# A change to a kernel

A Trainium2 kernel in raw Bass. Each change is traced through the code before it is run; then its result is given, and at the end why.

## The inputs

From the reference program:

~~~python
kernel_name = 'mk_vit_tower_postln_d2_tok_img256_r4_8ef08d'
~~~

The reference program's inputs, by name, type and shape:

~~~text
x: float32 [64, 1, 84, 84]
L0_tok_W: float32 [7, 64]
L0_tok_b: float32 [64]
L0_attn_Q: float32 [64, 64]
L0_attn_K: float32 [64, 64]
L0_attn_V: float32 [64, 64]
L0_ffn_Wr: float32 [64, 8]
L0_ffn_br: float32 [8]
L0_ffn_W1: float32 [8, 64, 64]
L0_ffn_b1: float32 [8, 64]
L0_ffn_g1: float32 [8, 64]
L0_ffn_be1: float32 [8, 64]
L0_ffn_m1: float32 [8, 64]
L0_ffn_v1: float32 [8, 64]
L0_ffn_W2: float32 [8, 64, 64]
L0_ffn_b2: float32 [8, 64]
L0_ffn_g2: float32 [8, 64]
L0_ffn_be2: float32 [8, 64]
L0_ffn_m2: float32 [8, 64]
L0_ffn_v2: float32 [8, 64]
L0_ffn_Wo: float32 [8, 64, 64]
L0_ffn_bo: float32 [8, 64]
L1_attn_E: float32 [64, 256]
L1_attn_Dx: float32 [256, 64]
L1_attn_Dy: float32 [256, 64]
L1_ffn_W_gat: float32 [64, 16]
L1_ffn_att_src: float32 [4, 4]
L1_ffn_att_dst: float32 [4, 4]
L1_ffn_b_gat: float32 [16]
L1_ffn_ln_gamma: float32 [16]
L1_ffn_ln_beta: float32 [16]
L1_ffn_W1: float32 [4, 64, 128]
L1_ffn_b1: float32 [4, 128]
L1_ffn_W2: float32 [4, 128, 64]
L1_ffn_b2: float32 [4, 64]
L1_ffn_edge_index: int32 [2, 262144]
~~~

## The kernel

This version passes the check below. Parts that the changes do not touch are left out, as marked.

~~~python
from contextlib import ExitStack
import numpy as np
import concourse.bass as bass
from concourse import mybir
ALU = mybir.AluOpType
ACT = mybir.ActivationFunctionType
F32 = mybir.dt.float32
BF16 = mybir.dt.bfloat16
I32 = mybir.dt.int32
AX_X = mybir.AxisListType.X
B, IMG = 64, 84
T, D = 64, 64
NTOK = B * T
P = 128
NC = NTOK // P
TILE = 512
NT = NTOK // TILE
CPT = TILE // P
EXP0, NPAIR = 8, 4
NSTATE, NH2 = 256, 2
EXP1, HID1 = 4, 128
HEADS = 4
# ... lines 23 to 26 left out
FAR = NTOK - 1
# ... lines 28 to 39 left out
PART = 256
ROW = 24
# ... lines 42 to 61 left out
def shape_constants():
# ... lines 63 to 72 left out
    pick = np.zeros((EXP0, NPAIR, P))
# ... lines 74 to 88 left out
    def __init__(self, eng, sem, base=0):
        self.eng, self.sem, self.base, self.n = eng, sem, base, 0
    def then(self, ins):
        self.mark(ins)
        self.wait()
# ... lines 94 to 99 left out
    def mark(self, ins):
        ins.then_inc(self.sem, 1)
        self.n += 1
        return self.n
# ... lines 104 to 107 left out
    st = ExitStack()
    st.sb = lambda name, shape, dt=F32: st.enter_context(nc.sbuf_tensor(name, shape, dt))
    st.sem = lambda name: new_semaphore(nc, G, name)
    return st
def new_semaphore(nc, G, name):
    G.semaphores.append(nc.alloc_semaphore(name=name))
# ... lines 114 to 118 left out
    G.semaphores = []
LG = 4
LC = NC // LG
class LayerNorm:
    def __init__(self, st, name, x, out, sq, xc=None):
# ... lines 124 to 144 left out
    def normalise(self, dve):
        own = self.steps
        for g in range(LG):
            c = slice(g * LC, (g + 1) * LC)
            dve.wait_ge(self.squared, g + 1)
            dve.tensor_reduce(self.var[:, c], self.sq[:, c, :], AX_X, ALU.add).then_inc(self.var_ready, 1)
# ... lines 151 to 157 left out
    def scalar(self, act, eps):
        for g in range(LG):
            c = slice(g * LC, (g + 1) * LC)
            act.wait_ge(self.centred, g + 1)
            act.activation(self.sq[:, c, :], self.x[:, c, :], ACT.Square).then_inc(self.squared, 1)
        act.wait_ge(self.var_ready, LG)
        act.activation(self.var[:, :], self.var[:, :], ACT.Sqrt, bias=eps, scale=1.0 / D).then_inc(self.std_ready, 1)
class ToFeatures:
    def __init__(self, st, name, src, dst, ready, ready_per_group):
        self.src, self.dst, self.ready, self.per = src, dst, ready, ready_per_group
        self.turned = st.sem(name + "_turned")
        self.kept_act = st.sem(name + "_kept_by_act")
        self.kept_dve = st.sem(name + "_kept_by_dve")
    def tensor(self, pe, G):
        for k in range(NT):
            if self.per:
                pe.wait_ge(self.ready, k * CPT // LC + 1)
# ... lines 175 to 177 left out
    def scalar(self, act, G):
        for k in range(0, NT, 2):
            act.wait_ge(self.turned, k + 1)
            act.copy(self.dst[:, k * TILE:(k + 1) * TILE], G.bank[k][0:D, :]).then_inc(self.kept_act, 1)
    def vector(self, dve, G):
        for k in range(1, NT, 2):
            dve.wait_ge(self.turned, k + 1)
            dve.tensor_copy(self.dst[:, k * TILE:(k + 1) * TILE], G.bank[k][0:D, :]).then_inc(self.kept_dve, 1)
    def wait(self, eng):
        eng.wait_ge(self.kept_act, NT // 2)
        eng.wait_ge(self.kept_dve, NT // 2)
def tokens_and_counts(nc, G, A):
    with stage(nc, G) as st:
        X = st.sb("images", [IMG, B, IMG])
# ... lines 192 to 221 left out
        e_in, c_in, own = st.sem("edges_in"), st.sem("hist_consts_in"), st.sem("counts_dve_steps")
# ... lines 223 to 230 left out
        with nc.Block() as block:
            @block.sync
            def _(sp):
                sp.dma_start(e_i[:, 0, :], ev[0]).then_inc(e_in, 16)
                sp.dma_start(e_i[:, 1, :], ev[1]).then_inc(e_in, 16)
                sp.dma_start(rows[:, :], A["c_rows"]).then_inc(par_in, 16)
                for i in range(0, 4, 2):
                    sp.dma_start(X[:, 16 * i:16 * i + 16, :], xv[:, 16 * i:16 * i + 16, :]).then_inc(img_in[i], 16)
                sp.dma_start(par[:, :], A["c_hi_parity"]).then_inc(c_in, 16)
                sp.dma_start(half[:, :], A["c_hi_half"]).then_inc(c_in, 16)
                sp.dma_start(G.ident[:, :], A["c_ident"]).then_inc(c_in, 16)
            @block.scalar
            def _(act):
# ... lines 244 to 246 left out
                for i in range(1, 4, 2):
                    act.dma_start(X[:, 16 * i:16 * i + 16, :], xv[:, 16 * i:16 * i + 16, :]).then_inc(img_in[i], 16)
                act.wait_ge(e_in, 32)
                act.copy(srcf[:, :], e_i[:, 0, :]).then_inc(float_s, 1)
                act.copy(dstf[:, :], e_i[:, 1, :]).then_inc(float_s, 1)
                act.wait_ge(lo_ready, 1)
                act.copy(lo[:, :], e_i[:, 1, :]).then_inc(float_s, 1)
                act.wait_ge(key_ready, 1)
                act.activation(G.keys[:, CAND:CAND + EW], srcf[:, :], ACT.Copy, bias=-1.0).then_inc(float_s, 1)
                for k in range(4):
                    act.wait_ge(wj_mm, k + 1)
                    act.copy(Wj[:, 8 * k:8 * k + 8, :], G.bank[4 + k][0:IMG, :]).then_inc(wj_kept, 1)
# ... lines 259 to 319 left out
            def _(dve):
                o = Steps(dve, own)
                dve.memset(zero[:, :], 0.0).then_inc(zero_s, 1)
                dve.wait_ge(e_in, 32)
# ... lines 324 to 335 left out
                dve.tensor_reduce(near_n[:, :], tmp[:, :], AX_X, ALU.add).then_inc(near_s, 1)
# ... lines 337 to 388 left out
def attention0_and_sort(nc, G, A):
    with stage(nc, G) as st:
# ... lines 391 to 394 left out
        Z = st.sb("z", [D, NTOK])
        HV = st.sb("h_and_v", [P, NC, 2 * D])
        other = st.sb("other_image", [P, P])
        S = st.sb("scores", [P, NC, P])
# ... lines 399 to 408 left out
        s_mm, s_max, s_neg, s_exp = st.sem("scores_mm"), st.sem("scores_max"), st.sem("scores_neg"), st.sem("probs")
# ... lines 410 to 420 left out
        ones = st.sb("ones_bf", [P, P], BF16)
# ... lines 422 to 446 left out
        rank_mm, read_s, sum_mm = st.sem("rank_mm"), st.sem("ranks_read"), st.sem("totals_mm")
        idx_s, scat, free = st.sem("slot_index_ready"), st.sem("slots_written"), st.sem("slot_buffers_free")
        cnt_s, cmax_s, seen = st.sem("bin_counted"), st.sem("bin_max_ready"), st.sem("slot_index_seen")
        left_s, lmax_s, seen_pe, seen_dve = (st.sem("left_ready"), st.sem("left_max_ready"), st.sem("ranks_read_seen"),
# ... lines 451 to 454 left out
        with nc.Block() as block:
            @block.gpsimd
            def _(pool):
# ... lines 458 to 464 left out
                with pool.Fori(0, n) as b:
                    pool.wait_ge(idx_s, b + 1)
                    pool.sem_inc(seen, 1)
# ... lines 468 to 487 left out
            def _(pe):
# ... lines 489 to 491 left out
                for k in range(NT):
                    pe.matmul(G.bank[k][0:D, :], GT[:, :], G.hT[:, k * TILE:(k + 1) * TILE],
                              start=True, stop=True).then_inc(z_mm, 1)
# ... lines 495 to 512 stand in the diff
                for k in range(4):
                    pe.wait_ge(t_act, 2 * k + 2)
# ... lines 515 to 526 left out
                with pe.Fori(0, n) as b:
# ... lines 528 to 538 left out
                    def total_rounds(js):
                        for t in range(16 * js[0], 16 * js[-1] + 16):
                            pe.matmul(total, ones[:, :], hot[:, t, :], start=False, stop=True, skip_group_check=True)
# ... lines 542 to 550 left out
                    add(zero[:, :], zero[:, :]).then_inc(sum_mm, 1)
                tf.tensor(pe, G)
            @block.scalar
            def _(act):
                act.wait_ge(g_mm, 1)
                act.copy(GT[:, :], G.bank[0][0:D, 0:D]).then_inc(g_kept, 1)
                for k in range(NT):
                    act.wait_ge(z_mm, k + 1)
                    act.copy(Z[:, k * TILE:(k + 1) * TILE], G.bank[k][0:D, :]).then_inc(z_act, 1)
                for k in range(NT):
                    act.wait_ge(hv_mm, k + 1)
                    act.copy(HV[:, k * CPT:(k + 1) * CPT, :], G.bank[k][:, :]).then_inc(hv_act, 1)
                for k in range(NT):
                    act.wait_ge(s_neg, k + 1)
                    for c in range(k * CPT, (k + 1) * CPT):
                        act.activation(S[:, c, :], S[:, c, :], ACT.Exp, bias=nmax[:, c:c + 1],
                                       accum_out=rsum[:, c:c + 1]).then_inc(s_exp, 1)
                for k in range(NT):
                    act.wait_ge(t_mm, k + 1)
                    act.copy(ET[:, k * CPT:(k + 1) * CPT, :], G.bank[k][:, :]).then_inc(t_act, 1)
                ln.scalar(act, G.ln_eps[:, 0:1])
                tf.scalar(act, G)
            @block.vector
            def _(dve):
                dve.memset(none[:, :], -1.0).then_inc(none_s, 1)
                dve.memset(ones[:, :], 1.0)
# ... lines 577 to 599 left out
                for k in range(NT):
                    dve.wait_ge(s_mm, k + 1)
                    for i in range(CPT):
# ... lines 603 to 606 left out
                        ins.then_inc(s_max, 1)
                    dve.wait_ge(s_max, (k + 1) * CPT)
# ... lines 609 to 612 left out
                with dve.Fori(0, n) as b:
                    o = Steps(dve, own, b * PER)
                    def rounds_of(work):
# ... lines 616 to 618 left out
                        dve.sem_inc(seen_dve, 1)
                        for js in ASKED:
                            at, j = o.n, js[0]
                            with dve.If(m - b * RB > j):
# ... lines 623 to 625 left out
                                dve.sem_inc(seen_dve, 1)
# ... lines 627 to 629 left out
                    def sort_round(keys):
                        def work(j):
                            for h in range(2):
                                top = sk[:, 16 * j + 8 * h:16 * j + 8 * h + 8]
                                o.then(dve.max(top, keys))
                                dve.sem_inc(seen_dve, 1)
                                o.then(dve.match_replace(keys, top, keys, -1.0))
                                dve.sem_inc(seen_dve, 1)
# ... lines 638 to 641 left out
                    dve.sem_inc(seen_dve, 1)
# ... lines 643 to 653 left out
                    dve.wait_ge(sum_mm, b)
                    o.mark(dve.tensor_copy(bin_f[:, :], full_i[:, :]))
                    o.then(dve.tensor_copy(bin_b[:, :], full_i[:, :]))
                    dve.sem_inc(seen_dve, 1)
# ... lines 658 to 664 left out
                    dve.sem_inc(seen_dve, 1)
                    for js in ASKED:
                        here = o.n
                        with dve.If(m - b * RB > js[0]):
                            for j in js:
                                one_hots(j)
                            dve.sem_inc(seen_dve, 1)
# ... lines 672 to 692 left out
                    dve.sem_inc(seen_dve, 1)
# ... lines 694 to 709 left out
                dve.wait_ge(sum_mm, n)
# ... lines 711 to 724 left out
                dve.wait_ge(s_exp, NC)
# ... lines 726 to 734 left out
def experts0(nc, G, A):
    with stage(nc, G) as st:
# ... lines 737 to 742 left out
        ones = st.sb("e0_ones", [1, P])
        pick = st.sb("e0_pick", [EXP0, NPAIR, P])
# ... lines 745 to 760 left out
        w_in, zero_s, bn_in = st.sem("e0_weights_in"), st.sem("e0_zeroed"), st.sem("e0_bn_in")
# ... lines 762 to 773 left out
        with nc.Block() as block:
# ... lines 775 to 779 left out
            def _(sp):
                sp.dma_start(W1[:, :, :].rearrange("d q (e h) -> d (q e) h", e=2),
                             A["L0_ffn_W1"].rearrange("e d h -> d e h")).then_inc(w_in, 16)
                sp.dma_start(Wo[:, :, :], A["L0_ffn_Wo"].rearrange("(q e) h d -> (e h) q d", e=2)).then_inc(w_in, 16)
                sp.dma_start(bo[:, :], A["L0_ffn_bo"]).then_inc(w_in, 16)
                sp.dma_start(Wr[:, :], A["L0_ffn_Wr"]).then_inc(w_in, 16)
                sp.dma_start(br[:, :], A["L0_ffn_br"].rearrange("(o e) -> o e", o=1)).then_inc(w_in, 16)
                sp.dma_start(pick[:, :, :], A["c_pick"]).then_inc(w_in, 16)
# ... lines 788 to 794 left out
            def _(pe):
                pe.wait_ge(w_in, 96)
# ... lines 797 to 799 left out
                pe.matmul(G.bank[7][:, 0:EXP0], ones[:, :], br[:, :], start=False, stop=True).then_inc(log_mm, 1)
                pe.wait_ge(gate_s, 1)
                pe.transpose(G.bank[6][0:EXP0, 0:P], gate[:, :], G.ident[:, :]).then_inc(gT_mm, 1)
# ... lines 803 to 841 left out
            def _(act):
# ... lines 843 to 867 left out
                ln.scalar(act, G.ln_eps[:, 0:1])
                tf.scalar(act, G)
            def residual(dve, k):
                dve.wait_ge(o_mm, k + 1)
                c = slice(k * CPT, (k + 1) * CPT)
                dve.tensor_tensor(R[:, c, :], G.bank[4 + k % 2][:, 0:CPT * D].rearrange("p (c d) -> p c d", d=D),
                                  G.tm[:, c, :], ALU.add).then_inc(o_s, 1)
            @block.vector
            def _(dve):
                o = Steps(dve, own)
                dve.memset(bn_eps[:, :], BN_EPS).then_inc(var_s, 1)
                dve.memset(ones[:, :], 1.0).then_inc(feat_s, 1)
                o.then(dve.tensor_reduce(feat[:, 0, :], G.hT[:, :].rearrange("d (b f) -> d f b", f=T), AX_X, ALU.add))
# ... lines 881 to 892 left out
                dve.tensor_reduce(gm[:, :], glog[:, :], AX_X, ALU.max, negate=True).then_inc(neg_s, 1)
# ... lines 894 to 900 left out
                for n in range(NT * NPAIR):
# ... lines 902 to 905 left out
                    dve.tensor_tensor(H2w[:, k % 2, q, :].rearrange("p (b f) -> p b f", f=T),
                                      H2[:, n % 2, :].rearrange("p (b f) -> p b f", f=T),
                                      wrep[:, q:q + 1, :].to_broadcast([P, TILE // T, T]), ALU.mult).then_inc(gw_s, 1)
                    if q == NPAIR - 1 and k >= 1:
                        residual(dve, k - 1)
                residual(dve, NT - 1)
                dve.wait_ge(o_s, NT)
                ln.vector(dve)
                tf.vector(dve, G)
def load_list(G, A, eng, k, list_in):
    eng.dma_start(G.raw[:, :], A["slots"].rearrange("(p s) o -> p (s o)", p=P)[:, bass.ds(k * PART, PART)]
                  ).then_inc(list_in, 16)
def sort_list(G, dve, o, rounds, seen=None):
    for j in rounds:
        top = G.sorted[:, 8 * j:8 * j + 8]
        o.then(dve.max(top, G.raw[:, :]))
        if seen is not None:
            dve.sem_inc(seen, 1)
        o.then(dve.match_replace(G.raw[:, :], top, G.raw[:, :], -1.0))
        if seen is not None:
            dve.sem_inc(seen, 1)
# ... lines 927 to 931 left out
def attention1(nc, G, A):
    with stage(nc, G) as st:
        DxT = st.sb("dx_t", [D, NSTATE])
# ... lines 935 to 944 stand in the diff
        small = st.sb("step_small", CH)
        gain = st.sb("step_gain", CH)
# ... lines 947 to 950 left out
        lnv = st.sb("lnv", [P, NC, D])
        xa = st.sb("xa", [P, NC, D])
# ... lines 953 to 962 stand in the diff
        lnv_n = LayerNorm(st, "lnv_n", G.tm, lnv, xb, xc=xa)
        lna = LayerNorm(st, "lna_n", xa, xb, lnv)
        lnw = LayerNorm(st, "lnw_n", xa, xb, lnv)
        lnh = LayerNorm(st, "lnh_n", xa, G.tm, lnv)
        ta = ToFeatures(st, "a_turn", xb, G.hT, lna.normed, True)
        th = ToFeatures(st, "ln3_turn", G.tm, G.hT, lnh.normed, True)
        with nc.Block() as block:
            @block.gpsimd
# ... lines 971 to 984 stand in the diff
                pe.wait_ge(ones_s, 1)
                def sums(k):
# ... lines 987 to 994 stand in the diff
                        n = 2 * k + g
                        if n >= 4:
                            pe.wait_ge(u_s, n - 3)
                        pe.matmul(G.bank[n % 4][:, :], DxT[:, g * P:(g + 1) * P], G.hT[:, k * TILE:(k + 1) * TILE],
                                  start=True, stop=True).then_inc(u_mm, 1)
# ... lines 1000 to 1007 stand in the diff
                        c = k * CPT + i
                        ins = pe.matmul(G.bank[2 * (k % 2) + i // 2][:, (i % 2) * 2 * P:(i % 2 + 1) * 2 * P],
                                        G.ident[0:NC, c:c + 1].to_broadcast([NC, P]),
                                        rates[:, :, :].rearrange("c r t -> c (r t)"), start=True, stop=True)
                    ins.then_inc(spread_mm, 1)
                spread(0)
                spread(1)
                for k in range(NT):
# ... lines 1016 to 1018 left out
                    for i in range(CPT):
                        c = slice((k * CPT + i) * P, (k * CPT + i + 1) * P)
                        for g in range(NH2):
                            ins = pe.matmul(G.bank[4 + k % 4][:, i * P:(i + 1) * P], X[:, g, c], X[:, g, c],
                                            start=(g == 0), stop=(g == NH2 - 1))
                    ins.then_inc(st_mm, 1)
                    if k + 2 < NT:
                        spread(k + 2)
                for k in range(4):
                    pe.wait_ge(sm_s, 2 * k + 2)
                    pe.wait_ge(lnv_n.normed, k + 1)
# ... lines 1030 to 1034 left out
                for k in range(NT):
                    pe.wait_ge(ta.kept_dve if k % 2 else ta.kept_act, k // 2 + 1)
                    for g in range(NH2):
# ... lines 1038 to 1042 left out
                        pe.matmul(G.bank[n % 8][:, :], DyT[:, g * P:(g + 1) * P], G.hT[:, k * TILE:(k + 1) * TILE],
                                  start=True, stop=True).then_inc(y_mm, 1)
                for k in range(4):
                    if k == 0:
                        pe.wait_ge(y_s, 16)
                    for i in range(8):
                        c = 8 * k + i
                        for g in range(NH2):
                            ins = pe.matmul(G.bank[k][:, i * D:(i + 1) * D], X[:, g, c * P:(c + 1) * P], Ew[:, g, :],
# ... lines 1052 to 1066 stand in the diff
                lnh.scalar(act, G.ln_eps[:, 0:1])
                th.scalar(act, G)
# ... lines 1069 to 1077 stand in the diff
                o.wait()
# ... lines 1079 to 1085 stand in the diff
                o.mark(dve.tensor_copy(by_image(gain, 1, 5), by_image(small, 0, 4)))
                o.mark(dve.scalar_tensor_tensor(out=by_image(gain, 5, T), in0=by_image(peak, 0, T - 5), scalar=0.0,
                                                in1=by_image(small, 4, T - 1), op0=ALU.is_equal, op1=ALU.mult))
# ... lines 1089 to 1101 left out
                dve.sem_inc(rate_s, 1)
                def mask(k):
                    dve.wait_ge(st_mm, k + 1)
                    dve.tensor_tensor(SM[:, k * CPT:(k + 1) * CPT, :],
                                      G.bank[4 + k % 4][:, :].rearrange("p (c t) -> p c t", t=P),
                                      decay[:, :].unsqueeze(1).to_broadcast([P, CPT, P]), ALU.mult).then_inc(sm_s, 1)
                for k in range(NT):
                    dve.wait_ge(spread_mm, k + 1)
                    for h in range(2):
                        bank = G.bank[2 * (k % 2) + h]
                        r3 = bank[:, :].rearrange("p (c r t) -> p c r t", c=2, r=2)
                        x3 = [X[:, g, k * TILE + h * 2 * P:k * TILE + (h + 1) * 2 * P].rearrange("p (c t) -> p c t", t=P)
                              for g in range(NH2)]
                        for g in range(NH2):
                            o.mark(dve.tensor_tensor(x3[g], x3[g], r3[:, :, 0, :], ALU.mult))
                        o.wait()
                        for g in range(NH2):
# ... lines 1119 to 1125 left out
                mask(NT - 1)
# ... lines 1127 to 1135 left out
                for n in range(2 * NT):
                    x = X[:, n % 2, (n // 2) * TILE:(n // 2 + 1) * TILE]
# ... lines 1138 to 1144 left out
                dve.wait_ge(v_s, 4)
                lnw.vector(dve)
                dve.wait_ge(lnw.normed, LG)
# ... lines 1148 to 1153 stand in the diff
        slot = st.sb("fill_slot", [P, 8])
        full = st.sb("fill_full", [P, 8])
        f_i = st.sb("fill_full_i", [P, 8], I32)
# ... lines 1157 to 1162 left out
        done, seen = st.sem("fill_done"), st.sem("fill_index_seen")
        per = PART // 8
        with nc.Block() as block:
            @block.gpsimd
            def _(pool):
# ... lines 1168 to 1170 left out
                with pool.If(n > 1):
                    with pool.Fori(0, (n - 1) * per) as i:
                        pool.wait_ge(idx_s, i + 1)
                        pool.sem_inc(seen, 1)
# ... lines 1175 to 1203 left out
def graph_and_experts(nc, G, A):
    with stage(nc, G) as st:
        sb, sem = st.sb, st.sem
        W1 = sb("e1_w1", [D, EXP1, HID1])
        b1 = sb("e1_b1", [HID1, EXP1])
# ... lines 1209 to 1219 stand in the diff
        row_i = sb("list_row_i", [P, NC], I32)
        rowf = sb("list_row", [P, NC])
        loc = sb("list_node", [P, PART])
# ... lines 1223 to 1225 left out
        mb = sb("after_penalty", [P, PART])
        endf = sb("segment_end", [P, NC])
# ... lines 1228 to 1234 stand in the diff
        MB = sb("edge_max_back", [P, HEADS, PART])
        Wt = sb("edge_weight", [P, HEADS, PART])
        MSG = sb("edge_msg", [P, 16, PART])
        ge = MSG[:, :, :].rearrange("p f n -> p (f n)").bitcast(BF16).rearrange("p (c n) -> p c n", c=NC)
        R = sb("segment_rows", [P, PART, ROW])
        HH = R[:, :, :].rearrange("p n f -> p (n f)")[:, 0:2 * EXP1 * TILE].rearrange("p (u e t) -> p u e t", u=2,
                                                                                      e=EXP1)
        N = sb("node_rows", [P, NC, ROW])
        m_run = sb("node_max", [P, NC, HEADS])
        m_new = sb("node_max_new", [P, NC, HEADS])
        den = sb("node_den", [P, NC, HEADS])
        agg = sb("node_agg", [P, NC, 16])
        lr = [sb(f"node_lrelu{i}", [P, NC, HEADS]) for i in range(3)]
        zz = sb("node_z", [P, 3, NC, HEADS])
        t16 = sb("node_t16", [P, NC, 16])
        gp = {n: sb("gat_" + n, [P, 16]) for n in ("bias", "gamma", "beta")}
        before = sb("expert_before", [P, 16])
        s1, s2, s3 = sb("gate_s1", [P, NC]), sb("gate_s2", [P, NC]), sb("gate_s3", [P, NC])
        sc, ex, rk = sb("gate_scores", [P, NC, EXP1]), sb("gate_exp", [P, NC, EXP1]), sb("gate_rank", [P, NC, EXP1])
        p1, p2 = sb("gate_pairs", [P, NC, EXP1, EXP1]), sb("gate_pairs2", [P, NC, EXP1, EXP1])
# ... lines 1255 to 1261 stand in the diff
        sq_a, sq_b, std_a, std_b, ex_a, ex_b = (sem("gate_centred"), sem("gate_squared"), sem("gate_var"),
                                                sem("gate_std"), sem("gate_logits"), sem("gate_exps"))
        PER, RPP = 512, PART // 8 * 2 + 8
        fold = PART // 16
        def per_node(x, n):
            return x.unsqueeze(3).to_broadcast([P, NC, HEADS, n])
        def passes(eng):
            return eng.value_load(G.passes[0:1, 0:1], min_val=1, max_val=NEDGE // PART)
# ... lines 1270 to 1288 stand in the diff
                n = passes(sp)
                with sp.Fori(0, n) as k:
                    with sp.If(k > 0):
                        sp.wait_ge(list_free, k)
                        load_list(G, A, sp, k, list_in)
                    sp.wait_ge(rows_s, k + 1)
                    sp.dma_start(A["ends"].rearrange("(p s) f -> p s f", p=P), R[:, :, :]).then_inc(rows_out, 16)
            @block.gpsimd
# ... lines 1297 to 1304 stand in the diff
                    pool.wait_ge(list_ready, k + 1)
                    pool.sem_inc(seen, 1)
                    for g in range(fold):
                        with pool.If(m + k * fold > g):
                            for j in range(16 * g, 16 * g + 16):
                                pool.indirect_dma_start(Gt[:, j, :], None, A["table"],
                                                        bass.IndirectOffsetOnAxis(ap=G.src_i[:, j:j + 1], axis=0)
                                                        ).then_inc(gat, 16)
                    pool.wait_ge(rows_out, 16 * k + 16)
                    pool.sem_inc(seen, 1)
                    for c in range(NC):
                        pool.indirect_dma_start(N[:, c, :], None, A["ends"],
                                                bass.IndirectOffsetOnAxis(ap=end_i[:, c:c + 1], axis=0)
# ... lines 1318 to 1331 stand in the diff
                        n = 2 * k + h
                        if n >= 2:
                            pe.wait_ge(x_s, n - 1)
                        pe.matmul(G.bank[6 + h][:, :], ones[:, :], b2[:, :, :].rearrange("o i f -> o (i f)"),
                                  start=True, stop=True)
                        for i in range(2):
                            for e in range(EXP1):
                                ins = pe.matmul(G.bank[6 + h][:, (i * EXP1 + e) * D:(i * EXP1 + e + 1) * D],
# ... lines 1340 to 1342 left out
                for k in range(NT):
                    for e in range(EXP1):
                        n = k * EXP1 + e
                        if n >= EXP1:
                            pe.wait_ge(gelu_s, n - EXP1 + 1)
                        pe.matmul(G.bank[2 + n % 4][:, :], W1[:, e, :], G.hT[:, k * TILE:(k + 1) * TILE], start=True,
# ... lines 1349 to 1351 left out
                layer2(NT - 1)
            def keep_experts(act, k):
                for n in (2 * k, 2 * k + 1):
                    act.wait_ge(l2_mm, n + 1)
                    act.copy(G.xo[:, 2 * n:2 * n + 2, :], G.bank[6 + n % 2][:, :]).then_inc(x_s, 1)
            @block.scalar
            def _(act):
                act.wait_ge(e_in, 80)
                for n in range(NT * EXP1):
                    k, e = n // EXP1, n % EXP1
# ... lines 1362 to 1366 left out
                    if k and e == EXP1 - 1:
                        keep_experts(act, k - 1)
                keep_experts(act, NT - 1)
# ... lines 1370 to 1380 left out
                act.activation(s3[:, :], s2[:, :], ACT.Sqrt, bias=G.ln_eps[:, 0:1], scale=1.0 / 16).then_inc(std_b, 1)
                act.wait_ge(ex_a, 1)
                act.activation(ex[:, :, :], sc[:, :, :], ACT.Exp).then_inc(ex_b, 1)
# ... lines 1384 to 1403 stand in the diff
                o.mark(dve.memset(cont[:, 0:1], 0.0))
                o.mark(dve.memset(contb[:, PART - 1:PART], 0.0))
                o.mark(dve.memset(N[:, :, 16:20], 1.0))
                o.mark(dve.tensor_copy(N[:, :, 0:16], G.tab[:, :, 0:16]))
                o.mark(dve.tensor_copy(N[:, :, 20:24], G.tab[:, :, 16:20]))
                o.mark(dve.tensor_copy(den[:, :, :], G.n_far[:, :].unsqueeze(2).to_broadcast([P, NC, HEADS])))
                dve.wait_ge(far_in, 16)
                o.mark(dve.tensor_tensor(agg[:, :, :], G.n_far[:, :].unsqueeze(2).to_broadcast([P, NC, 16]),
                                         G.far[:, 0:16].unsqueeze(1).to_broadcast([P, NC, 16]), ALU.mult))
                o.then(dve.tensor_scalar(s1[:, :], G.n_far[:, :], 0.0, -BIG, ALU.is_equal, ALU.mult))
                o.then(dve.tensor_tensor(m_run[:, :, :], s1[:, :].unsqueeze(2).to_broadcast([P, NC, HEADS]),
                                         G.far[:, 16:20].unsqueeze(1).to_broadcast([P, NC, HEADS]), ALU.add))
                def merge(f, step):
                    f.then(dve.tensor_tensor(m_new[:, :, :], m_run[:, :, :], N[:, :, 20:24], ALU.max))
                    for i, m in enumerate((m_run[:, :, :], N[:, :, 20:24], m_new[:, :, :])):
                        f.mark(dve.tensor_tensor(lr[i][:, :, :], m, G.tab[:, :, 20:24], ALU.add))
# ... lines 1420 to 1443 left out
                with dve.Fori(0, n) as k:
                    f = Steps(dve, own, k * PER)
                    with dve.If(k > 0):
                        r = Steps(dve, sort_s, k * RPP)
                        dve.wait_ge(list_in, 16 * k)
                        dve.sem_inc(seen_dve, 1)
                        sort_list(G, dve, r, range(PART // 8), seen_dve)
# ... lines 1451 to 1458 left out
                    f.then(dve.tensor_tensor(ge[:, :, :], G.sorted[:, :].unsqueeze(1).to_broadcast([P, NC, PART]),
                                             thr[:, :].unsqueeze(2).to_broadcast([P, NC, PART]), ALU.is_ge))
                    f.then(dve.tensor_reduce(endf[:, :], ge[:, :, :], AX_X, ALU.add))
# ... lines 1462 to 1468 left out
                    for c in range(NC):
                        own_score = (Wt, MB)[c % 2]
                        for h in range(HEADS):
                            f.mark(dve.tensor_scalar(own_score[:, h, :], loc[:, :], float(c),
                                                     G.tab[:, c, 20 + h:21 + h], ALU.is_equal, ALU.mult))
# ... lines 1474 to 1476 left out
                    dve.wait_ge(gat, m * 256 + k * (16 * PART))
# ... lines 1478 to 1484 left out
                    dve.wait_ge(x_s, 2 * NT)
# ... lines 1486 to 1543 left out
                other = sc[:, :, :].unsqueeze(2).to_broadcast([P, NC, EXP1, EXP1])
                mine = sc[:, :, :].unsqueeze(3).to_broadcast([P, NC, EXP1, EXP1])
                o.mark(dve.tensor_tensor(p1[:, :, :, :], other, mine, ALU.is_gt))
                o.mark(dve.tensor_tensor(p2[:, :, :, :], other, mine, ALU.is_equal))
                o.then(dve.tensor_reduce(s1[:, :], sc[:, :, :], AX_X, ALU.max))
                o.mark(dve.tensor_tensor(p2[:, :, :, :].rearrange("p c e f -> p c (e f)"),
                                         p2[:, :, :, :].rearrange("p c e f -> p c (e f)"),
                                         before[:, :].unsqueeze(1).to_broadcast(b16), ALU.mult))
                o.then(dve.tensor_tensor(sc[:, :, :], sc[:, :, :], s1[:, :].unsqueeze(2).to_broadcast([P, NC, EXP1]),
# ... lines 1553 to 1555 left out
                o.then(dve.tensor_reduce(rk[:, :, :], p1[:, :, :, :], AX_X, ALU.add))
# ... lines 1557 to 1559 left out
                o.then(dve.tensor_reduce(s2[:, :], ex[:, :, :], AX_X, ALU.add))
                o.then(dve.reciprocal(s2[:, :], s2[:, :]))
                o.then(dve.tensor_tensor(G.gates[:, :, :], ex[:, :, :],
                                         s2[:, :].unsqueeze(2).to_broadcast([P, NC, EXP1]), ALU.mult))
def combine(nc, G, A):
    with stage(nc, G) as st:
# ... lines 1566 to 1569 left out
        with nc.Block() as block:
            @block.vector
            def _(dve):
                o = Steps(dve, own)
                for e in range(EXP1):
                    g = G.gates[:, :, e:e + 1].to_broadcast([P, NC, D])
# ... lines 1576 to 1579 left out
            def _(act):
                ln.scalar(act, G.ln_eps[:, 0:1])
# ... lines 1582 to 1588 left out
def program(nc, A):
    A["slots"] = nc.dram_tensor("bin_slots", [NSLOT, 1], F32).ap()
    A["table"] = nc.dram_tensor("node_table", [NTOK, ROW], F32).ap()
    A["ends"] = nc.dram_tensor("segment_table", [P * PART, ROW], F32).ap()
    G = Shared()
    with stage(nc, G) as st:
        G.bank = [st.enter_context(nc.psum_tensor(f"bank{i}", [P, TILE], F32)) for i in range(8)]
        G.hT = st.sb("h_features", [D, NTOK])
        G.ident = st.sb("ident", [P, P])
        G.ln_eps = st.sb("ln_eps", [P, 1])
        G.rounds = st.sb("sort_rounds", [P, 1], I32)
        G.batches = st.sb("sort_batches", [P, 1], I32)
        G.slot_key = st.sb("slot_key", [P, SORTED])
        G.slot_idx = st.sb("slot_index", [P, SORTED], I32)
        G.passes = st.sb("graph_passes", [P, 1], I32)
        G.groups = st.sb("first_groups", [P, 1], I32)
        G.n_bin = st.sb("n_bin", [P, 1])
        G.n_far = st.sb("n_far", [P, NC])
        G.keys = st.sb("edge_keys_then_tokens", [P, CAND + EW])
        G.tm = G.keys[:, 0:NC * D].rearrange("p (c d) -> p c d", d=D)
        tokens_and_counts(nc, G, A)
        G.raw = st.sb("list_raw", [P, PART])
        G.sorted = st.sb("list_sorted", [P, PART])
        G.valid = st.sb("list_valid", [P, PART])
        G.key_i = st.sb("list_key_i", [P, PART], I32)
        G.place_i = st.sb("list_place_i", [P, PART], I32)
        G.src_i = st.sb("list_src_i", [P, PART], I32)
# ... lines 1616 to 1624 stand in the diff
        graph_and_experts(nc, G, A)
        combine(nc, G, A)
_INS = ["x", "L0_tok_W", "L0_tok_b", "L0_attn_Q", "L0_attn_K", "L0_attn_VT", "L0_ffn_Wr", "L0_ffn_br", "L0_ffn_W1",
        "L0_ffn_W2", "L0_ffn_Wo", "L0_ffn_bo", "L1_attn_DxT", "L1_attn_DyT", "L1_attn_ET", "L1_ffn_W_gat",
        "L1_ffn_att_src", "L1_ffn_att_dst", "L1_ffn_b_gat", "L1_ffn_ln_gamma", "L1_ffn_ln_beta", "L1_ffn_W1",
# ... lines 1630 to 1638 left out
def kernel(**inputs):
# ... lines 1640 to 1644 left out
    arrays, A = {}, {}
    def declare(name, a):
        arrays[f"in_{name}"] = np.ascontiguousarray(a)
        return nc.dram_tensor(f"in_{name}", a.shape, mybir.dt.from_np(a.dtype), kind="ExternalInput").ap()
    for name in _INS:
        A[name] = declare(name, data[name])
# ... lines 1651 to 1653 left out
        A[name] = declare(name, consts[name])
# ... lines 1655 to 1658 left out
~~~

## The check

Each version is built for the chip and then run in the instruction-level simulator with its race detector on. The run must end, and the outputs must be finite and agree with the reference within bounds. A version can fail by a data race, a semaphore race, a deadlock, NaN or inf, wrong values, a read of memory that it has not written, or a refusal by the build. The simulator fills memory that was never written with NaN and refuses most reads of bytes that still belong to an earlier tile. The race detector takes semaphore waits and drains, with what follows from them, as order. Queue order serves between TensorE's matmuls and transposes, except in the row-tile case below; on another engine it does not order a compute instruction's write after an earlier compute instruction's read, whatever the distance. It also counts as data races, when nothing orders them, two engines on one PSUM bank and 32-partition quadrant, reads included; two matmuls from different row tiles of one tiling mode into one bank and quadrant; and two Pool instructions in which different Q7 cores both read or both write the same 16 partitions, the cores being counted from each operand's start partition. A wait on an engine's compute instruction covers its earlier compute instructions. Most reads of SBUF or PSUM bytes last written under another tensor's name are refused, padding included.

## Change 1, to the kernel above

~~~diff
--- before.py
+++ after.py
@@ -495,18 +495,19 @@
                 for k in range(NT):
                     pe.wait_ge(z_act, k + 1)
                     for i in range(CPT):
+                        c = slice((k * CPT + i) * P, (k * CPT + i + 1) * P)
+                        ins = pe.matmul(G.bank[k][:, i * P:(i + 1) * P], Z[:, c], G.hT[:, c], start=True, stop=True)
+                    ins.then_inc(s_mm, 1)
+                for k in range(NT):
+                    pe.wait_ge(s_max, (k + 1) * CPT)
+                    for i in range(CPT):
                         c = k * CPT + i
                         ins = pe.matmul(G.bank[k][:, i * P:(i + 1) * P], G.hT[:, c * P:(c + 1) * P], IV[:, :],
                                         start=True, stop=True)
                     ins.then_inc(hv_mm, 1)
                 for k in range(NT):
+                    pe.wait_ge(s_exp, (k + 1) * CPT)
                     pe.wait_ge(hv_act, k + 1)
-                    for i in range(CPT):
-                        c = slice((k * CPT + i) * P, (k * CPT + i + 1) * P)
-                        ins = pe.matmul(G.bank[k][:, i * P:(i + 1) * P], Z[:, c], G.hT[:, c], start=True, stop=True)
-                    ins.then_inc(s_mm, 1)
-                for k in range(NT):
-                    pe.wait_ge(s_exp, (k + 1) * CPT)
                     for i in range(CPT):
                         ins = pe.transpose(G.bank[k][:, i * P:(i + 1) * P], S[:, k * CPT + i, :], G.ident[:, :])
                     ins.then_inc(t_mm, 1)
@@ -935,10 +936,9 @@
         DyT = st.sb("dy_t", [D, NSTATE])
         Ew = st.sb("e_w", [P, NH2, D])
         decay = st.sb("decay", [P, P])
-        ones = st.sb("ones_col", [P, 1])
+        pick = st.sb("pick_chunk", [P, 2 * NC - 1])
         X = st.sb("state_x", [P, NH2, NTOK])
         CH = [NC, P]
-        tok_sum = st.sb("token_sums", [P, NC])
         u = st.sb("step_sums", CH)
         first = st.sb("step_is_first", CH)
         peak = st.sb("step_peak", CH)
@@ -953,10 +953,16 @@
         xb = st.sb("xb", [P, NC, D])
         par_in = st.sem("attn1_params_in")
         ones_s = st.sem("attn1_ones")
-        u_mm, u_s, sum_mm, sum_s = st.sem("u_mm"), st.sem("u_relu"), st.sem("sum_mm"), st.sem("sum_kept")
+        u_mm, u_s, sum_mm = st.sem("u_mm"), st.sem("u_relu"), st.sem("sum_mm")
         own, x_s = st.sem("attn1_dve_steps"), st.sem("state_x_ready")
+        Wg = st.sb("gat_w", [D, ROW])
+        att = st.sb("gat_att", [D, 2, HEADS * EXP1])
+        wa = st.sb("gat_w_att", [D, 2, HEADS * EXP1])
+        w_in, wg_s, tab_mm, tab_s, tab_out = (st.sem("gat_weights_in"), st.sem("gat_w_ready"), st.sem("table_mm"),
+                                              st.sem("table_kept"), st.sem("table_out"))
+        gt_s = st.sem("gathered_zeroed")
         scat, all_out = st.sem("slots_written_2"), st.sem("all_slots_written")
-        list_in, turn_mm, rate_s, spread_mm = (st.sem("first_list_in"), st.sem("sums_turned"), st.sem("rates_ready"),
+        list_in, rate_s, spread_mm = (st.sem("first_list_in"), st.sem("rates_ready"),
                                                st.sem("rates_spread"))
         st_mm, sm_s, a_mm, a_s = st.sem("st_mm"), st.sem("sm_masked"), st.sem("a_mm"), st.sem("a_kept")
         y_mm, y_s, v_mm, v_s = st.sem("y_mm"), st.sem("y_s"), st.sem("v_mm"), st.sem("v_kept")
@@ -971,14 +977,23 @@
             def _(pool):
                 scatter_last_batch(G, A, pool, scat, range(MIDDLE, RB))
                 pool.sem_inc(all_out, 1)
+                pool.memset(G.gathered[:, :, :], 0.0).then_inc(gt_s, 1)
+                pool.wait_ge(gt_s, 1)
             @block.sync
             def _(sp):
                 sp.dma_start(DxT[:, :], A["L1_attn_DxT"]).then_inc(par_in, 16)
                 sp.dma_start(DyT[:, :], A["L1_attn_DyT"]).then_inc(par_in, 16)
                 sp.dma_start(Ew[:, :, :], A["L1_attn_ET"].rearrange("(g p) d -> p g d", g=NH2)).then_inc(par_in, 16)
                 sp.dma_start(decay[:, :], A["c_decay"]).then_inc(par_in, 16)
+                sp.dma_start(Wg[:, 0:16], A["L1_ffn_W_gat"]).then_inc(w_in, 16)
+                for i, n in enumerate((A["L1_ffn_att_src"], A["L1_ffn_att_dst"])):
+                    sp.dma_start(att[:, i, :], n.rearrange("(o h) e -> o (h e)", o=1).to_broadcast([D, 16])
+                                 ).then_inc(w_in, 16)
                 sp.wait_ge(all_out, 1)
                 load_list(G, A, sp, 0, list_in)
+                sp.wait_ge(tab_s, 2)
+                sp.dma_start(A["table"].rearrange("(c p) f -> p c f", p=P), G.tab[:, :, :]).then_inc(tab_out, 16)
+                sp.wait_ge(tab_out, 16)
             @block.tensor
             def _(pe):
                 pe.wait_ge(par_in, 64)
@@ -987,8 +1002,9 @@
                     pe.wait_ge(u_s, 2 * k + 2)
                     for c in range(k * CPT, (k + 1) * CPT):
                         for g in range(NH2):
-                            ins = pe.matmul(G.bank[4][:, c:c + 1], X[:, g, c * P:(c + 1) * P], ones[:, :],
-                                            start=(g == 0), stop=(g == NH2 - 1))
+                            ins = pe.matmul(G.bank[5][0:NC, 0:P], pick[:, NC - 1 - c:2 * NC - 1 - c],
+                                            X[:, g, c * P:(c + 1) * P], start=(c == 0 and g == 0),
+                                            stop=(c == NC - 1 and g == NH2 - 1))
                     return ins
                 for k in range(NT):
                     for g in range(NH2):
@@ -1000,8 +1016,6 @@
                     if k:
                         sums(k - 1)
                 sums(NT - 1).then_inc(sum_mm, 1)
-                pe.wait_ge(sum_s, 1)
-                pe.transpose(G.bank[5][0:NC, 0:P], tok_sum[:, :], G.ident[:, :]).then_inc(turn_mm, 1)
                 pe.wait_ge(rate_s, 1)
                 def spread(k):
                     for i in range(CPT):
@@ -1052,15 +1066,23 @@
                                             start=(g == 0), stop=(g == NH2 - 1))
                     ins.then_inc(v_mm, 1)
                 th.tensor(pe, G)
+                pe.wait_ge(wg_s, 1)
+                for h in range(2):
+                    pe.wait_ge(th.kept_act, 2 * h + 2)
+                    pe.wait_ge(th.kept_dve, 2 * h + 2)
+                    for i in range(16):
+                        c = 16 * h + i
+                        ins = pe.matmul(G.bank[h][:, i * ROW:(i + 1) * ROW], G.hT[:, c * P:(c + 1) * P], Wg[:, :],
+                                        start=True, stop=True)
+                    ins.then_inc(tab_mm, 1)
             @block.scalar
             def _(act):
                 for n in range(2 * NT):
+                    if n == 4:
+                        lnv_n.scalar(act, G.ln_eps[:, 0:1])
                     act.wait_ge(u_mm, n + 1)
                     act.activation(X[:, n % 2, (n // 2) * TILE:(n // 2 + 1) * TILE], G.bank[n % 4][:, :],
                                    ACT.Relu).then_inc(u_s, 1)
-                lnv_n.scalar(act, G.ln_eps[:, 0:1])
-                act.wait_ge(sum_mm, 1)
-                act.copy(tok_sum[:, :], G.bank[4][:, 0:NC]).then_inc(sum_s, 1)
                 lna.scalar(act, G.ln_eps[:, 0:1])
                 ta.scalar(act, G)
                 lnw.scalar(act, G.ln_eps[:, 0:1])
@@ -1069,9 +1091,15 @@
             @block.vector
             def _(dve):
                 o = Steps(dve, own)
-                dve.memset(ones[:, :], 1.0).then_inc(ones_s, 1)
+                o.then(dve.memset(pick[:, :], 0.0))
+                dve.memset(pick[:, NC - 1:NC], 1.0).then_inc(ones_s, 1)
                 lnv_n.centre(dve)
                 lnv_n.normalise(dve)
+                dve.wait_ge(w_in, 48)
+                o.then(dve.tensor_tensor(wa[:, :, :], att[:, :, :], Wg[:, 0:16].unsqueeze(1).to_broadcast([D, 2, 16]),
+                                         ALU.mult))
+                dve.tensor_reduce(Wg[:, 16:24], wa[:, :, :].rearrange("d s (h e) -> d (s h) e", e=EXP1), AX_X,
+                                  ALU.add).then_inc(wg_s, 1)
                 dve.wait_ge(list_in, 16)
                 sort_list(G, dve, o, range(0, EARLY_SORT))
                 o.mark(dve.memset(first[:, :], 1.0))
@@ -1079,7 +1107,7 @@
                 o.then(dve.memset(first[:, ::T], 0.0))
                 def by_image(x, a, b):
                     return x[:, :].rearrange("c (b t) -> c b t", t=T)[:, :, a:b]
-                dve.wait_ge(turn_mm, 1)
+                dve.wait_ge(sum_mm, 1)
                 o.then(dve.tensor_copy(u[:, :], G.bank[5][0:NC, 0:P]))
                 o.then(dve.tensor_tensor_scan(peak[:, :], first[:, :], u[:, :], 0.0, ALU.mult, ALU.max))
                 o.then(dve.tensor_scalar(small[:, :], peak[:, :], L1_EPS, DECAY / L1_EPS - 1.0, ALU.is_lt, ALU.mult))
@@ -1148,6 +1176,10 @@
                 o.then(dve.tensor_tensor(xa[:, :, :], xb[:, :, :], G.tm[:, :, :], ALU.add))
                 lnh.vector(dve)
                 th.vector(dve, G)
+                for h in range(2):
+                    dve.wait_ge(tab_mm, h + 1)
+                    dve.tensor_copy(G.tab[:, 16 * h:16 * h + 16, :], G.bank[h][:, 0:16 * ROW].rearrange(
+                        "p (c f) -> p c f", f=ROW)).then_inc(tab_s, 1)
 def graph_fill(nc, G, A):
     with stage(nc, G) as st:
         base = st.sb("fill_base", [P, 8])
@@ -1209,11 +1241,7 @@
         W2 = sb("e1_w2", [HID1, EXP1, D])
         b2 = sb("e1_b2", [1, 2, EXP1 * D])
         ones = sb("e1_ones", [1, P])
-        Wg = sb("gat_w", [D, ROW])
-        att = sb("gat_att", [D, 2, HEADS * EXP1])
-        wa = sb("gat_w_att", [D, 2, HEADS * EXP1])
-        w_in, e_in, wg_s = sem("gat_weights_in"), sem("e1_weights_in"), sem("gat_w_ready")
-        tab_mm, tab_s, tab_out, far_in = sem("table_mm"), sem("table_kept"), sem("table_out"), sem("far_row_in")
+        e_in, far_in, ones_s = sem("e1_weights_in"), sem("far_row_in"), sem("e1_ones_ready")
         l1_mm, gelu_s, l2_mm, x_s = sem("e1_l1_mm"), sem("e1_gelu"), sem("e1_l2_mm"), sem("e1_out_kept")
         thr_i = sb("node_thresholds_i", [P, NC], I32)
         thr = sb("node_thresholds", [P, NC])
@@ -1228,7 +1256,7 @@
         have = sb("node_has_edges", [P, NC])
         no = sb("no_edges_penalty", [P, NC])
         end_i = sb("segment_end_i", [P, NC], I32)
-        Gt = sb("gathered", [P, PART, ROW])
+        Gt = G.gathered
         AS = sb("edge_src", [P, HEADS, PART])
         AD = sb("edge_dst", [P, HEADS, PART])
         MF = sb("edge_max", [P, HEADS, PART])
@@ -1255,7 +1283,7 @@
         list_ready = sem("list_ready")
         par_in, iota_s, own0, own = sem("gat_params_in"), sem("list_iotas"), sem("graph_dve_setup"), sem("graph_dve_steps")
         list_free, list_in, sort_s = sem("list_free"), sem("list_in"), sem("list_sorting")
-        gat, gt_s, seen, seen_dve = sem("rows_gathered"), sem("gathered_zeroed"), sem("pool_seen"), sem("dve_seen")
+        gat, seen, seen_dve = sem("rows_gathered"), sem("pool_seen"), sem("dve_seen")
         dif_s, w_s, rows_s, rows_out, ends_in = (sem("exponents_ready"), sem("weights_ready"), sem("segment_rows_ready"),
                                                  sem("segment_rows_out"), sem("node_rows_in"))
         nd_s, ne_s = sem("rescale_exponents"), sem("rescales_ready")
@@ -1270,19 +1298,12 @@
         with nc.Block() as block:
             @block.sync
             def _(sp):
-                sp.dma_start(Wg[:, 0:16], A["L1_ffn_W_gat"]).then_inc(w_in, 16)
-                for i, n in enumerate((A["L1_ffn_att_src"], A["L1_ffn_att_dst"])):
-                    sp.dma_start(att[:, i, :], n.rearrange("(o h) e -> o (h e)", o=1).to_broadcast([D, 16])
-                                 ).then_inc(w_in, 16)
+                sp.dma_start(G.far[:, :], A["table"][FAR:FAR + 1, :].to_broadcast([P, ROW])).then_inc(far_in, 16)
                 sp.dma_start(W1[:, :, :], A["L1_ffn_W1"].rearrange("e d h -> d e h")).then_inc(e_in, 16)
                 sp.dma_start(b1[:, :], A["L1_ffn_b1T"]).then_inc(e_in, 16)
                 sp.dma_start(W2[:, :, :], A["L1_ffn_W2"].rearrange("e h d -> h e d")).then_inc(e_in, 16)
                 for i in range(2):
                     sp.dma_start(b2[:, i, :], A["L1_ffn_b2"].rearrange("(o e) d -> o (e d)", o=1)).then_inc(e_in, 16)
-                sp.wait_ge(tab_s, 2)
-                sp.dma_start(A["table"].rearrange("(c p) f -> p c f", p=P), G.tab[:, :, :]).then_inc(tab_out, 16)
-                sp.wait_ge(tab_out, 16)
-                sp.dma_start(G.far[:, :], A["table"][FAR:FAR + 1, :].to_broadcast([P, ROW])).then_inc(far_in, 16)
                 for n, a in (("bias", A["L1_ffn_b_gat"]), ("gamma", A["L1_ffn_ln_gamma"]), ("beta", A["L1_ffn_ln_beta"])):
                     sp.dma_start(gp[n][:, :], a.rearrange("(o f) -> o f", o=1).to_broadcast([P, 16])).then_inc(par_in, 16)
                 sp.dma_start(before[:, :], A["c_before"]).then_inc(par_in, 16)
@@ -1297,8 +1318,6 @@
             def _(pool):
                 pool.iota(thr_i[:, :], [[2 * NTOK, NC]], base=0, channel_multiplier=0).then_inc(iota_s, 1)
                 pool.iota(row_i[:, :], [[0, NC]], base=0, channel_multiplier=PART).then_inc(iota_s, 1)
-                pool.wait_ge(gt_s, 1)
-                pool.wait_ge(tab_out, 16)
                 n = passes(pool)
                 m = pool.value_load(G.groups[0:1, 0:1], min_val=1, max_val=fold)
                 with pool.Fori(0, n) as k:
@@ -1318,14 +1337,8 @@
                                                 ).then_inc(ends_in, 16)
             @block.tensor
             def _(pe):
-                pe.wait_ge(wg_s, 1)
-                for h in range(2):
-                    for i in range(16):
-                        c = 16 * h + i
-                        ins = pe.matmul(G.bank[h][:, i * ROW:(i + 1) * ROW], G.hT[:, c * P:(c + 1) * P], Wg[:, :],
-                                        start=True, stop=True)
-                    ins.then_inc(tab_mm, 1)
                 pe.wait_ge(e_in, 80)
+                pe.wait_ge(ones_s, 1)
                 def layer2(k):
                     pe.wait_ge(gelu_s, EXP1 * (k + 1))
                     for h in range(2):
@@ -1384,20 +1397,9 @@
             @block.vector
             def _(dve):
                 o = Steps(dve, own0)
-                dve.memset(Gt[:, :, :], 0.0).then_inc(gt_s, 1)
                 dve.sem_inc(list_ready, 1)
                 dve.sem_inc(sort_s, RPP)
-                o.mark(dve.memset(ones[:, :], 1.0))
-                dve.wait_ge(w_in, 48)
-                o.then(dve.tensor_tensor(wa[:, :, :], att[:, :, :], Wg[:, 0:16].unsqueeze(1).to_broadcast([D, 2, 16]),
-                                         ALU.mult))
-                dve.tensor_reduce(Wg[:, 16:24], wa[:, :, :].rearrange("d s (h e) -> d (s h) e", e=EXP1), AX_X,
-                                  ALU.add).then_inc(wg_s, 1)
-                for h in range(2):
-                    dve.wait_ge(tab_mm, h + 1)
-                    dve.tensor_copy(G.tab[:, 16 * h:16 * h + 16, :], G.bank[h][:, 0:16 * ROW].rearrange(
-                        "p (c f) -> p c f", f=ROW)).then_inc(tab_s, 1)
-                dve.wait_ge(tab_s, 2)
+                dve.memset(ones[:, :], 1.0).then_inc(ones_s, 1)
                 dve.wait_ge(iota_s, 2)
                 o.mark(dve.tensor_copy(thr[:, :], thr_i[:, :]))
                 o.mark(dve.tensor_copy(rowf[:, :], row_i[:, :]))
@@ -1616,9 +1618,10 @@
         attention0_and_sort(nc, G, A)
         experts0(nc, G, A)
         fresh_semaphores(nc, G)
+        G.gathered = st.sb("gathered", [P, PART, ROW])
+        G.tab = st.sb("node_rows_own", [P, NC, ROW])
         attention1(nc, G, A)
         graph_fill(nc, G, A)
-        G.tab = st.sb("node_rows_own", [P, NC, ROW])
         G.far = st.sb("far_row", [P, ROW])
         G.gates = st.sb("gates", [P, NC, EXP1])
         G.xo = st.sb("expert_out", [P, NC, EXP1 * D])
~~~

### Trace

1. Hunks in order.
   - attention0 PE: scores move ahead of HV in `G.bank[0..7]`; waits on `s_max` and `s_exp`.
   - attention1 tiles: `ones`, `tok_sum` go; `pick` [128, 63] comes.
   - Semaphores: `sum_s`, `turn_mm` go; `w_in`, `wg_s`, `tab_mm`, `tab_s`, `tab_out`, `gt_s` come, with `Wg`, `att`, `wa`.
   - Pool: memset of `G.gathered`. Sync: weight loads, table store.
   - PE: `sums` accumulates into bank 5; transpose removed; table matmuls into banks 0 and 1.
   - ACT: `lnv_n.scalar` moves to n == 4; `tok_sum` copy removed.
   - DVE: `pick`, `wa`, `Wg[:, 16:24]`, wait on `sum_mm`, `G.tab` copies.
   - graph_and_experts: same work removed; `G.far` load first; `ones_s` added.
   - program: `G.gathered`, `G.tab` allocated before attention1.

2. attention0, bank k. Z is written by PE and read by ACT (`z_act`). Scores k waits `z_act >= k + 1`: k=0 waits 1, k=7 waits 8. `Z[:, c]` for k is exactly columns copied by Z copy k. HV then waits `s_max >= (k + 1) * CPT`: 4 for k=0, 16 for k=3, 32 for k=7. DVE increments `s_max` once per chunk after `wait_ge(s_mm, k + 1)`. The reading instructions (603 to 606) are left out, but ACT's Exp reads the scores only from `S`, so DVE moves the scores out of PSUM, and a wait on a DVE instruction covers its earlier ones. HV overwrites the bank after that read.

3. Could this order form a cycle? ACT runs Z copies, HV copies, Exp, ET copies. HV copy 0 needs `hv_mm` 1, thus `s_max` 4, thus scores 0 and DVE. All scores precede HV on PE and need only `z_act`, earlier on ACT. The printed DVE waits in that loop are `s_mm` and its own `s_max`. Exp waits `s_neg`, from DVE. Transposes wait `s_exp` and `hv_act`, both behind HV on ACT, so bank k has been read before it is overwritten. No cycle is visible.

4. `pick` values. DVE zeroes 63 columns, waits through `o.then`, sets column 31 to 1.0 and increments `ones_s`. PE waits `ones_s` 1, which covers both writes. For c=0 the slice is 31:63, one at output row 0; c=16 gives 15:47, one at row 16; c=31 gives 0:32, one at row 31. Each slice is [128, 32], moving operand [128, 128], output [32, 128]. So row c receives the partition sum of both g, exactly the former transposed sums; other rows gain 0.

5. Accumulation in bank 5. `start` is true only at c=0, g=0; `stop` only at c=31, g=1. The Trainium skill's PSUM page says a first matmul clears bits over its whole bank in the written quadrants, and later ones add where set. Does another start land in bank 5 in between? The interleaved `u_mm` matmuls use `n % 4`, banks 0 to 3. State matmuls reach bank 5 only after `rate_s`. The 64 terms survive.

6. Reading bank 5. `sums(NT - 1).then_inc(sum_mm, 1)` marks the last matmul, and DVE waits `sum_mm` 1 before copying [32, 128] to `u`. PE next waits `rate_s`, issued by DVE after that copy and its step waits. Bank 4 has no ACT reader any more.

7. ACT at n == 4. Does `lnv_n.scalar` stall PE forever? PE waits `u_s` for n-3, so it pauses after four banks. `lnv_n` needs `centred` and `var_ready`, from DVE's `centre` and `normalise`, which come before any DVE wait on `w_in`, `list_in` or `sum_mm`. ACT then proceeds to n=4..15. No cycle.

8. Weights. Three DMAs on `w_in` total 48; DVE waits 48. `wa` is [64, 2, 16], `att` and broadcast `Wg[:, 0:16]` match; `o.then` precedes the reduce. The reduce gives [64, 8] into `Wg[:, 16:24]`, so all 24 columns are written before `wg_s`. PE waits `wg_s` 1, which inherits the DMA order through DVE.

9. Table matmuls. For h=0, tokens 0:2048 are tiles k=0..3: ACT copies 0 and 2 (`kept_act` 2), DVE copies 1 and 3 (`kept_dve` 2). For h=1 the waits are 4 and 4, all eight tiles. Bank 0 was read by ACT at k=0 and bank 1 by DVE at k=1, both covered by the first pair of waits. Each output uses 16 * 24 = 384 of 512 columns; chunks are disjoint and each is complete with one matmul. ACT and DVE still emptying banks 4 to 7 do not meet banks 0 and 1.

10. `G.tab`. DVE waits `tab_mm` h + 1, copies 16 rows from bank h; PE may be writing bank 1 while DVE reads bank 0, different banks. Sync waits `tab_s` 2, stores, and waits `tab_out` 16 before its block ends. DVE reaches these copies after `th.vector`, whose `turned` needs only PE transposes ahead of the table matmuls.

11. Removed graph waits. The Pool's `gt_s` and `tab_out` waits and DVE's `tab_s` 2 wait are replaced by ends of attention1: Pool waits `gt_s` 1, sync waits `tab_out` 16, and the block boundary plus graph_fill stand between. The kernel reuses banks and `hT` across blocks with only that boundary, so the blocks join the engines. `G.far` now loads first from the finished table; DVE still waits `far_in` 16.

12. `G.gathered` is zeroed and read under one name; `Gt` is an alias. An fp32 SBUF memset is legal on Pool. `G.tab` likewise is fully written under its name. In graph, `ones` is covered by PE's `ones_s` wait, formerly implied by `wg_s`. `e_in` still sums to 80. `own0` counts are relative to `o`.

13. Space and semaphores. attention1 gains 24576 + 3072 bytes plus under 1 KiB; its visible large tiles (X 32 KiB, three of 8 KiB, the masked states) leave room, though the full total cannot be formed. Graph loses about 350 bytes. Semaphores: plus 4 in attention1, minus 5 in graph.

14. The riskiest access is HV overwriting score banks; `pe.wait_ge(s_max, (k + 1) * CPT)` closes it. The next is the cross-block table and zero fill, closed by the two trailing waits. No fault was found, so the forecast is a pass, with hidden lines as the remaining doubt.

Verdict before the run: it passes the check (chance of passing: 86 in 100).

### Result

The version passed the check.

## Why change 1 passed

A near version failed with a data race:

~~~text
RaceCondition: Single-core race (core 0)
READ(e1_ones) without proper synchronization with prior op WRITE(e1_ones) which is DVE instruction #2006, but this READ is only synchronized with DVE instructions through #2005.
Prior Instruction I-9999 : DVE Memset out=[dt.float32@e1_ones_set:[[128, 1], [1, 128]]] mode=Const constant=1065353216  update:S[graph_dve_setup]++1
Current Instruction I-9645 :  PE Matmult wait:S[e1_gelu]>=4 out=[dt.float32@bank6_set:[[512, 128], [1, 512]]] in=[dt.float32@e1_b2_set:[[512, 1], [1, 512]], dt.float32@e1_ones_set:[[128, 1], [1, 128]]] start_tensor_calc=True stop_tensor_calc=True tile_size=(32, 128) tile_position=(0, 0) 
~~~

From that version to this one:

~~~diff
--- before.py
+++ after.py
@@ -1242,5 +1242,5 @@
         b2 = sb("e1_b2", [1, 2, EXP1 * D])
         ones = sb("e1_ones", [1, P])
-        e_in, far_in = sem("e1_weights_in"), sem("far_row_in")
+        e_in, far_in, ones_s = sem("e1_weights_in"), sem("far_row_in"), sem("e1_ones_ready")
         l1_mm, gelu_s, l2_mm, x_s = sem("e1_l1_mm"), sem("e1_gelu"), sem("e1_l2_mm"), sem("e1_out_kept")
         thr_i = sb("node_thresholds_i", [P, NC], I32)
@@ -1339,4 +1339,5 @@
             def _(pe):
                 pe.wait_ge(e_in, 80)
+                pe.wait_ge(ones_s, 1)
                 def layer2(k):
                     pe.wait_ge(gelu_s, EXP1 * (k + 1))
@@ -1399,5 +1400,5 @@
                 dve.sem_inc(list_ready, 1)
                 dve.sem_inc(sort_s, RPP)
-                o.mark(dve.memset(ones[:, :], 1.0))
+                dve.memset(ones[:, :], 1.0).then_inc(ones_s, 1)
                 dve.wait_ge(iota_s, 2)
                 o.mark(dve.tensor_copy(thr[:, :], thr_i[:, :]))
~~~

The place that could most easily break is the constant row `ones` in graph_and_experts. VectorE writes it and TensorE reads it in `layer2` as the stationary operand of the bias matmul into bank 6.

Before the change, TensorE's first wait there was `wg_s`, raised by a VectorE `tensor_reduce` that came after the memset of `ones`. A wait on an engine's compute instruction covers its earlier compute instructions, so the memset was covered. The change moves that reduce and its wait into attention1, and the cover goes with them.

The near version kept `o.mark(dve.memset(ones[:, :], 1.0))`, which raises only `graph_dve_setup`. TensorE waited on `e_in` and on `gelu_s`, which ScalarE raises. The message names this pair: the read of `e1_ones` is synchronized with VectorE "through #2005", while the memset is #2006.

The passing version raises `ones_s` on the memset itself, and `pe.wait_ge(ones_s, 1)` stands before every `layer2` matmul. The rule, that engines are ordered only by semaphores, comes from the Trainium skill's architecture page, and the message applies it.

On a chip. No chip run of this version is shown, and a pass in the simulator leaves that open.

The trace in hindsight. Step 12 decided it: it says `ones` is covered by `ones_s`, "formerly implied by `wg_s`", which is the real risk, though step 14 ranks other accesses as riskier. Step 13 is right at "minus 5 in graph": graph loses `w_in`, `wg_s`, `tab_mm`, `tab_s`, `tab_out` and `gt_s` and gains `ones_s`, which is six out, one in; "plus 4 in attention1" is right too (six new, two gone). Step 6 is false as worded at "Bank 4 has no ACT reader any more": the `tok_sum` copy is gone, but `ta.scalar` and `th.scalar` still copy `G.bank[k]` at k = 4. Steps 2 and 3 rested on left-out VectorE lines for the score evacuation and for the absence of a cycle, step 11 on the block boundary, and step 13 on a space total that cannot be formed. The pass settles these for the simulator.

To carry over. When a change moves a block that ends in a semaphore wait to another stage, list every earlier write of the signalling engine that the wait also covered, and check that each remaining cross-engine reader is still ordered after that write by a semaphore wait or a drain, or by what follows from them.
